# Cross-attention over a short context, with residual and layer norms

A Trainium2 kernel in Tile, and a series of changes to it. Each change is traced through the code, then its result is given.

The kernel folds the text projection, its mean and its variance into one matrix `mu` per context batch, so each 128-row tile of `x` needs one group of matmuls (`project`) for both its scores and its row scale. A software pipeline runs over 64 tiles: `turn` transposes on the vector engine, `score` and `scale_scores` form logits, `exponential` runs on the scalar engine, and `turn_weights`, `apply`, `residual`, `squares` and the norm steps follow some steps later. The keys and values of batches 1 to 3 are made by the generator `prepare`, advanced one `next(steps)` per step. SBUF pools rotate slots by tag, and PSUM is shared by `ps1` (one buffer a tag) and `ps2` (two buffers a tag). Data dependencies between engines are synchronised automatically, and `in_program_order` keeps every engine's instructions in the order in which the code writes them.

## The reference

~~~python
import numpy as np
import jax
import jax.numpy as jnp
def _softmax(x, axis=-1):
    return jax.nn.softmax(x, axis=axis)
def _gelu(x):
    return jax.nn.gelu(x, approximate=True)
def _silu(x):
    return jax.nn.silu(x)
def _sigmoid(x):
    return jax.nn.sigmoid(x)
def _layernorm(x, axis=-1, eps=1e-05):
    m = jnp.mean(x, axis=axis, keepdims=True)
    v = jnp.var(x, axis=axis, keepdims=True)
    return (x - m) / jnp.sqrt(v + eps)
def _scatter_add(tgt, idx, src, axis=0):
    return tgt.at[idx].add(src)
def _segment_sum(src, seg, n):
    return jax.ops.segment_sum(src, seg, n)
kernel_name = 'mk_xattn_seq_d1_seqx_r2_b31990'
def setup_inputs(seed: int=0):
    np.random.seed(seed)
    _w = jnp.asarray
    def _rec_inputs():
        import jax
        import jax.numpy as jnp
        _rk = jax.random.key(seed)
        x = -0.0003929 + 0.9999 * jax.random.normal(jax.random.fold_in(_rk, 1), (4, 2048, 512), jnp.float32)
        _lenS = 2048 - jax.random.randint(jax.random.fold_in(_rk, 7), (4,), 0, max(1, 2048 // 4) + 1, jnp.int32)
        _lenS2 = 77 - jax.random.randint(jax.random.fold_in(_rk, 8), (4,), 0, max(1, 77 // 4) + 1, jnp.int32)
        _ctx_768P = jax.random.normal(jax.random.fold_in(_rk, 11), (4, 16, 384), jnp.float32)
        _ctx_768c = jax.random.dirichlet(jax.random.fold_in(_rk, 511), 0.3 * jnp.ones((16,), jnp.float32), (4, 77))
        _ctx_768t = jnp.einsum('bsk,bkd->bsd', _ctx_768c, _ctx_768P)
        _ctx_768t = _ctx_768t * jax.lax.rsqrt(jnp.mean(jnp.square(_ctx_768t)) + 1e-12) * 0.953939
        ctx_768 = -5.15168e-05 + 0.999825 * (_ctx_768t + 0.3 * jax.random.normal(jax.random.fold_in(_rk, 611), (4, 77, 384), jnp.float32))
        return (x, ctx_768)
    x, ctx_768 = _rec_inputs()
    def _L0_xattn_setup():
        import jax, jax.numpy as jnp
        import numpy as np
        D_TEXT, D_AUDIO, D_HID = (512, 384, 512)
        EPS = 1e-05
        def layer_norm(x, gamma, beta):
            mu = jnp.mean(x, axis=-1, keepdims=True)
            var = jnp.mean(jnp.square(x - mu), axis=-1, keepdims=True)
            return (x - mu) * jax.lax.rsqrt(var + EPS) * gamma + beta
        key = jax.random.key(seed)
        ks = jax.random.split(key, 8)
        B, L, S = (16, 512, 1024)
        def xavier(k, shape):
            bound = np.sqrt(6.0 / (shape[0] + shape[1]))
            return jax.random.uniform(k, shape, jnp.float32, -bound, bound)
        return {'H_l': jax.random.normal(ks[0], (B, L, D_TEXT), jnp.float32), 'H_a': jax.random.normal(ks[1], (B, S, D_AUDIO), jnp.float32), 'W_text': xavier(ks[2], (D_TEXT, D_HID)), 'b_text': jnp.zeros((D_HID,), jnp.float32), 'W_audio': xavier(ks[3], (D_AUDIO, D_HID)), 'b_audio': jnp.zeros((D_HID,), jnp.float32), 'W_out': xavier(ks[4], (D_HID, D_HID)), 'b_out': jnp.zeros((D_HID,), jnp.float32), 'g1': jnp.ones((D_HID,), jnp.float32), 'beta1': jnp.zeros((D_HID,), jnp.float32), 'g2': jnp.ones((D_HID,), jnp.float32), 'beta2': jnp.zeros((D_HID,), jnp.float32), 'g_out': jnp.ones((D_HID,), jnp.float32), 'beta_out': jnp.zeros((D_HID,), jnp.float32)}
    _L0_xattn_all = _L0_xattn_setup()
    _L0_xattn_in = {k: v for k, v in _L0_xattn_all.items() if k in ('W_text', 'b_text', 'W_audio', 'b_audio', 'W_out', 'b_out', 'g1', 'beta1', 'g2', 'beta2', 'g_out', 'beta_out')}
    del _L0_xattn_all
    return {'x': x, 'ctx_768': ctx_768, 'L0_xattn_W_text': _L0_xattn_in['W_text'], 'L0_xattn_b_text': _L0_xattn_in['b_text'], 'L0_xattn_W_audio': _L0_xattn_in['W_audio'], 'L0_xattn_b_audio': _L0_xattn_in['b_audio'], 'L0_xattn_W_out': _L0_xattn_in['W_out'], 'L0_xattn_b_out': _L0_xattn_in['b_out'], 'L0_xattn_g1': _L0_xattn_in['g1'], 'L0_xattn_beta1': _L0_xattn_in['beta1'], 'L0_xattn_g2': _L0_xattn_in['g2'], 'L0_xattn_beta2': _L0_xattn_in['beta2'], 'L0_xattn_g_out': _L0_xattn_in['g_out'], 'L0_xattn_beta_out': _L0_xattn_in['beta_out']}
def reference(x, ctx_768, L0_xattn_W_text, L0_xattn_b_text, L0_xattn_W_audio, L0_xattn_b_audio, L0_xattn_W_out, L0_xattn_b_out, L0_xattn_g1, L0_xattn_beta1, L0_xattn_g2, L0_xattn_beta2, L0_xattn_g_out, L0_xattn_beta_out):
    import jax
    import jax.numpy as jnp
    def _L0_xattn_ref(H_l, H_a, W_text, b_text, W_audio, b_audio, W_out, b_out, g1, beta1, g2, beta2, g_out, beta_out):
        import jax, jax.numpy as jnp
        import numpy as np
        D_TEXT, D_AUDIO, D_HID = (512, 384, 512)
        EPS = 1e-05
        def layer_norm(x, gamma, beta):
            mu = jnp.mean(x, axis=-1, keepdims=True)
            var = jnp.mean(jnp.square(x - mu), axis=-1, keepdims=True)
            return (x - mu) * jax.lax.rsqrt(var + EPS) * gamma + beta
        text_p = jnp.einsum('bld,dh->blh', H_l, W_text) + b_text
        audio_p = jnp.einsum('bsd,dh->bsh', H_a, W_audio) + b_audio
        Q = layer_norm(text_p, g1, beta1)
        K = layer_norm(audio_p, g2, beta2)
        V = audio_p
        scale = 1.0 / np.sqrt(D_HID).astype(np.float32)
        scores = jnp.einsum('blh,bsh->bls', Q, K) * scale
        alpha = jax.nn.softmax(scores, axis=-1)
        H_hyper = jnp.einsum('bls,bsh->blh', alpha, V)
        H_hyper = jnp.einsum('blh,hk->blk', H_hyper, W_out) + b_out
        return layer_norm(H_hyper + H_l, g_out, beta_out)
    x = _L0_xattn_ref(x, ctx_768, L0_xattn_W_text, L0_xattn_b_text, L0_xattn_W_audio, L0_xattn_b_audio, L0_xattn_W_out, L0_xattn_b_out, L0_xattn_g1, L0_xattn_beta1, L0_xattn_g2, L0_xattn_beta2, L0_xattn_g_out, L0_xattn_beta_out)
    return x
_drawn_inputs = setup_inputs
def setup_inputs(seed=0):
    import zlib
    import numpy as np
    out = dict(_drawn_inputs(seed))
    spreads = {'L0_xattn_b_text': (0.0, 0.431),
     'L0_xattn_b_audio': (0.0, 0.1),
     'L0_xattn_b_out': (0.0, 0.1),
     'L0_xattn_g1': (1.0, 0.2),
     'L0_xattn_beta1': (0.0, 0.413),
     'L0_xattn_g2': (1.0, 0.2),
     'L0_xattn_beta2': (0.0, 0.8),
     'L0_xattn_g_out': (1.0, 0.2),
     'L0_xattn_beta_out': (0.0, 0.1)}
    factors = {}
    for name, (base, spread) in spreads.items():
        noise = np.random.default_rng([zlib.crc32(name.encode()), seed]).standard_normal(out[name].shape)
        drawn = base * np.exp(spread * noise) if base else spread * noise
        out[name] = jnp.asarray(drawn.astype(out[name].dtype))
    for name, factor in factors.items():
        out[name] = (out[name] * factor).astype(out[name].dtype)
    return out
~~~

## The kernel

This version passes the check below.

~~~python
import math
from contextlib import ExitStack
import concourse.bass as bass
import concourse.tile as tile
from concourse import mybir
from concourse.masks import make_identity
from concourse._compat import with_exitstack
F32 = mybir.dt.float32
AF = mybir.ActivationFunctionType
ALU = mybir.AluOpType
AX = mybir.AxisListType
P = 128
EPS = 1e-5
def in_program_order(tc):
    last = {}
    for i in tc.nc.cur_bb.bb.instructions:
        if i.engine in last:
            tc.add_manual_dep(
                i,
                last[i.engine],
                mybir.DependencyInfo(mybir.DependencyClass.NoSync, mybir.DependencyReason.DATA),
                reason="program order",
            )
        last[i.engine] = i.name
@with_exitstack
def tile_xattn(
    ctx: ExitStack,
    tc: tile.TileContext,
    x: bass.AP,
    ctx_768: bass.AP,
    w_text: bass.AP,
    b_text: bass.AP,
    w_audio: bass.AP,
    b_audio: bass.AP,
    w_out: bass.AP,
    b_out: bass.AP,
    g1: bass.AP,
    beta1: bass.AP,
    g2: bass.AP,
    beta2: bass.AP,
    g_out: bass.AP,
    beta_out: bass.AP,
    out: bass.AP,
):
    nc = tc.nc
    B, L, D = x.shape
    S, DA = ctx_768.shape[1:]
    H = w_text.shape[1]
    ND, NA, NH = D // P, DA // P, H // P
    T = 4
    NG = L // (T * P)
    scale = 1.0 / math.sqrt(H)
    const = ctx.enter_context(tc.tile_pool(name="const", bufs=1))
    prep = ctx.enter_context(tc.tile_pool(name="prep", bufs=1))
    batch = ctx.enter_context(tc.tile_pool(name="batch", bufs=1))
    xio = ctx.enter_context(tc.tile_pool(name="xio", bufs=4))
    xqs = ctx.enter_context(tc.tile_pool(name="xqs", bufs=2))
    scrap = ctx.enter_context(tc.tile_pool(name="scrap", bufs=1))
    soft = ctx.enter_context(tc.tile_pool(name="soft", bufs=4))
    work = ctx.enter_context(tc.tile_pool(name="work", bufs=3))
    zs = ctx.enter_context(tc.tile_pool(name="zs", bufs=11))
    small = ctx.enter_context(tc.tile_pool(name="small", bufs=14))
    ps1 = ctx.enter_context(tc.tile_pool(name="ps1", bufs=1, space=bass.MemoryType.PSUM))
    ps2 = ctx.enter_context(tc.tile_pool(name="ps2", bufs=2, space=bass.MemoryType.PSUM))
    def bank(tag, name):
        return (ps2 if tag == "h" else ps1).tile([P, 4, P], F32, tag=tag, name=name)
    R = 32
    Q = P // R
    S1 = S + 1
    Y0 = P - S1
    YD = P
    def ypair(name):
        return ps2.tile([P, 8 * P], F32, tag="y", name=name)
    def load(name, shape, src):
        t = const.tile(shape, F32, name=name)
        nc.sync.dma_start(out=t, in_=src)
        return t
    cad = ctx_768.rearrange("b s d -> (b s) d")
    ca = {0: [load("ca0", [S, DA], cad[:S])]}
    wc = const.tile([P, ND, H], F32, name="wc")
    wcd = w_text.rearrange("(k p) h -> p k h", p=P)
    nc.sync.dma_start(out=wc[:, :2], in_=wcd[:, :2])
    nc.sync.dma_start(out=wc[:, 2:], in_=wcd[:, 2:])
    wa = load("wa", [P, NA, H], w_audio.rearrange("(k p) h -> p k h", p=P))
    ba = load("ba", [P, H], b_audio.partition_broadcast(P))
    vec_rows = const.tile([3 * NH, P], F32, name="vec_rows")
    for i, v in enumerate((g1, g2, beta2)):
        nc.sync.dma_start(
            out=vec_rows[i * NH : (i + 1) * NH, :], in_=v.rearrange("(j p) -> j p", p=P)
        )
    bc = load("bc", [P, H], b_text.partition_broadcast(P))
    groups = [(b, g) for b in range(B) for g in range(NG)]
    xs, xq = {}, {}
    def load_x(i):
        if i < len(groups):
            b, g = groups[i]
            t = xio.tile([P, T, D], F32, tag="x", name=f"x_{i}")
            nc.sync.dma_start(
                out=t,
                in_=x[b, g * T * P : (g + 1) * T * P, :].rearrange("(t p) d -> p t d", p=P),
            )
            xs[i] = t
    def spread_x(i):
        if i < len(groups):
            t = xqs.tile([P, Q, T, P], F32, tag="xq", name=f"xq_{i}")
            for a in range(Q):
                src = xs[i][a * R : (a + 1) * R].rearrange("j t (k q i) -> j q (t k) i", q=Q, i=R)
                for q in range(Q):
                    nc.sync.dma_start(
                        out=t[q * R : (q + 1) * R, a].rearrange("j t (k i) -> j (t k) i", i=R),
                        in_=src[:, q],
                    )
            xq[i] = t
    load_x(0)
    spread_x(0)
    be1 = load("be1", [P, H], beta1.partition_broadcast(P))
    wo = load("wo", [P, NH, H], w_out.rearrange("(k p) h -> p k h", p=P))
    bo = load("bo", [P, H], b_out.partition_broadcast(P))
    load_x(1)
    spread_x(1)
    ca[1] = [
        load(f"ca{r}", [min(P, B * S - r), DA], cad[r : min(r + P, B * S)]) for r in range(S, B * S, P)
    ]
    go = load("go", [P, H], g_out.partition_broadcast(P))
    beo = load("beo", [P, H], beta_out.partition_broadcast(P))
    ident = const.tile([P, P], F32, name="ident")
    make_identity(nc, ident)
    mhalf = const.tile([P, T], F32, name="mhalf")
    nc.gpsimd.memset(mhalf, -0.5)
    warm = const.tile([P, T], F32, name="warm")
    nc.scalar.activation(warm, mhalf, AF.Exp)
    pw = [ypair(f"wct_ps_{i}") for i in range(2)]
    def keep_warm(n):
        for i in range(n):
            nc.tensor.transpose(pw[1][:, (i % 4) * P : (i % 4 + 1) * P], ident, ident)
    def rsqrt(dst, v):
        nc.gpsimd.tensor_tensor(dst, v, mhalf[: v.shape[0], : v.shape[1]], ALU.pow)
    wct = const.tile([P, NH, D], F32, name="wct")
    bct = const.tile([P, NH, P], F32, name="bct")
    be1t = const.tile([P, NH, P], F32, name="be1t")
    vec = const.tile([P, 3 * NH], F32, name="vec")
    mu = [const.tile([P, ND, S1 + D], F32, name=f"mu_{i}") for i in range(2)]
    made, later = {}, {}
    def flat(t):
        return t.rearrange("p k q -> p (k q)")
    def prepare(batches, last_columns):
        b0, nb = batches[0], len(batches)
        in_slots = not last_columns
        N = nb * S
        N1 = N + last_columns
        blocks = [slice(r, min(r + P, N)) for r in range(0, N, P)]
        va, kn, mvs, krs = [], [], [], []
        def keyed_tile(name, chunks, n):
            t = prep.tile([P, chunks * (B - 1) * S], F32, name=f"{name}_{b0}", tag=name)
            return t[:, : chunks * n].rearrange("p (k n) -> p k n", n=n)
        cat = keyed_tile("cat", NA, N)
        vat = keyed_tile("vat", NH, N)
        kt = keyed_tile("kt", NH, N)
        kg = keyed_tile("kg", NH, N1)
        def turned_rows(rows, src, tag):
            n = rows.stop - rows.start
            pt = bank("prep" if in_slots or tag == "vat" else "et", f"{tag}_ps_{b0}_{rows.start}")
            for k in range(src.shape[1] // P):
                nc.tensor.transpose(
                    pt[:, k, :n], src[:n, k * P : (k + 1) * P], ident[:n, :n]
                )
            return pt[:, : src.shape[1] // P, :n]
        def product(rows, keys, weights, tag, m):
            n = rows.stop - rows.start
            pv = flat(bank("prep" if in_slots else "h", f"{tag}_ps_{b0}_{rows.start}"))
            for k in range(m):
                nc.tensor.matmul(
                    pv[:n, :],
                    lhsT=keys[:, k, rows],
                    rhs=weights[:, k, :],
                    start=(k == 0),
                    stop=(k == m - 1),
                )
            return pv[:n, :]
        for i, rows in enumerate(blocks):
            pt = turned_rows(rows, ca[b0][i], "cat")
            yield
            nc.scalar.copy(cat[:, :, rows], pt)
        yield
        def statistics(i, pv):
            n = pv.shape[0]
            va.append(prep.tile([P, H], F32, name=f"va_{b0}_{i}", tag=f"va{i}"))
            nc.vector.tensor_tensor(va[i][:n], pv, ba[:n], ALU.add)
            st = prep.tile([P, 6], F32, name=f"kst_{b0}_{i}", tag=f"kst{i}")
            nc.vector.bn_stats(st[:n], va[i][:n])
            mvs.append(prep.tile([P, 2], F32, name=f"kmv_{b0}_{i}", tag=f"kmv{i}"))
            nc.vector.bn_aggr(mvs[i][:n], st[:n])
            krs.append(prep.tile([P, 1], F32, name=f"kr_{b0}_{i}", tag=f"kr{i}"))
            nc.vector.tensor_scalar_add(krs[i][:n], mvs[i][:n, 1:2], EPS)
            rsqrt(krs[i][:n], krs[i][:n])
        def normed(i, n):
            kn.append(prep.tile([P, H], F32, name=f"kn_{b0}_{i}", tag=f"kn{i}"))
            nc.vector.tensor_scalar(
                kn[i][:n], va[i][:n], mvs[i][:n, 0:1], krs[i][:n], ALU.subtract, ALU.mult
            )
        for i, rows in enumerate(blocks):
            pv = product(rows, cat, wa, "va", NA)
            yield
            if i:
                normed(i - 1, P)
            statistics(i, pv)
        yield
        normed(len(blocks) - 1, pv.shape[0])
        for i, rows in enumerate(blocks):
            pt = turned_rows(rows, va[i], "vat")
            yield
            nc.scalar.copy(vat[:, :, rows], pt)
            pt = turned_rows(rows, kn[i], "kt")
            yield
            if last_columns:
                nc.vector.tensor_copy(kg[:, :, N:N1], bct[:, :, 0:1])
            for j in range(NH):
                nc.scalar.activation(
                    kt[:, j, rows],
                    pt[:, j, :],
                    AF.Identity,
                    scale=vec[:, NH + j : NH + j + 1],
                    bias=vec[:, 2 * NH + j : 2 * NH + j + 1],
                )
                nc.vector.tensor_scalar(
                    kg[:, j, rows], kt[:, j, rows], vec[:, j : j + 1], None, ALU.mult
                )
        yield
        per = min(ND, 4 * P // N1)
        for k0 in range(0, ND, per):
            pm = flat(bank("prep" if in_slots else "h", f"m_ps_{b0}_{k0}"))
            for k in range(k0, min(k0 + per, ND)):
                c = (k - k0) * N1
                for j in range(NH):
                    nc.tensor.matmul(
                        pm[:, c : c + N1],
                        lhsT=wct[:, j, k * P : (k + 1) * P],
                        rhs=kg[:, j, :],
                        start=(j == 0),
                        stop=(j == NH - 1),
                    )
            yield
            ks = slice(k0, min(k0 + per, ND))
            pm = pm[:, : per * N1].rearrange("p (k n) -> p k n", n=N1)
            for i, b in enumerate(batches):
                if b > 1:
                    later[b] = later.get(b) or batch.tile([P, ND, S], F32, name=f"m_{b}", tag=f"m{b}")
                m = later[b] if b > 1 else mu[b][:, :, :S]
                nc.scalar.copy(m[:, ks, :], pm[:, :, i * S : (i + 1) * S])
            if last_columns:
                nc.scalar.mul(mu[b0][:, ks, S:S1], pm[:, :, N:N1], 2.0)
        uws = [batch.tile([P, 2, S1], F32, name=f"uw_{b}", tag=f"uw{b}") for b in batches]
        vws = [batch.tile([P, H], F32, name=f"vw_{b0}_{i}", tag=f"vw{b0}_{i}") for i in range(len(blocks))]
        pu = flat(bank("prep", f"uw_ps_{b0}"))
        for i, (rows, keys, n) in enumerate(((bct, kg, N1), (be1t, kt, N))):
            for j in range(NH):
                nc.tensor.matmul(
                    pu[:, i * N1 : i * N1 + n],
                    lhsT=rows[:, j, :],
                    rhs=keys[:, j, :],
                    start=(j == 0),
                    stop=(j == NH - 1),
                )
        if nb == 1:
            by_batch = [vws[0][:S]]
        else:
            by_batch = [vws[0][:S]] + [
                batch.tile([S, H], F32, name=f"vw_{b}", tag=f"vwb{b}") for b in batches[1:]
            ]
        for b, uw, vw in zip(batches, uws, by_batch):
            made[b] = mu[b % 2], uw, vw
        yield
        for i, uw in enumerate(uws):
            for v in range(2):
                nc.vector.tensor_copy(uw[:, v, :S], pu[:, v * N1 + i * S : v * N1 + (i + 1) * S])
        if last_columns:
            nc.vector.tensor_scalar_add(uws[0][:, 0, S:], pu[:, N:N1], H * EPS)
        else:
            for uw in uws:
                nc.vector.tensor_copy(uw[:, 0, S:], made[0][1][:, 0, S:])
        for i, rows in enumerate(blocks):
            pv = product(rows, vat, wo, "vw", NH)
            yield
            nc.vector.tensor_tensor(vws[i][: pv.shape[0]], pv, bo[: pv.shape[0]], ALU.add)
        if nb > 1:
            for i, vw in list(enumerate(by_batch))[1:]:
                lo, hi = i * S, (i + 1) * S
                for r, rows in enumerate(blocks):
                    a, z = max(lo, rows.start), min(hi, rows.stop)
                    if a < z:
                        nc.sync.dma_start(
                            out=vw[a - lo : z - lo], in_=vws[r][a - rows.start : z - rows.start]
                        )
    NT = len(groups) * T
    turned = {}
    def turn(n):
        i, t = divmod(n, T)
        if n < NT:
            xt = work.tile([P, ND, P], F32, name=f"xt_{n}", tag="xt")
            nc.vector.transpose(
                xt.rearrange("p k (a j) -> p a k j", j=R),
                xq[i][:, :, t].rearrange("p a (k i) -> p a k i", i=R),
            )
            turned[n] = xt
    END = NT - 12
    CATCH_UP = (56, 58, 60, 62)
    NORMS = [1, 1, 1, 2] * 3
    batches, start = [], 0
    for size in [T] * (END // T) + [2] * 4 + [1] * 4:
        batches.append(range(start, start + size))
        start += size
    batch_of = {n: tiles for tiles in batches for n in tiles}
    def by_vector(n):
        return n % T == T - 1 or n >= NT - 2
    def applies(n):
        return 2 if n >= NT or n in CATCH_UP else 1
    def norms(n):
        if n < END:
            return bool(to_norm) and to_norm[0] % T == n % T
        return NORMS[n - END] if n - END < len(NORMS) else 2
    ys, state, kept = {}, {}, []
    class Batch:
        def __init__(self, tiles):
            f, self.tiles, self.m = tiles[0], tiles, len(tiles)
            self.uw, self.vw = made[groups[f // T][0]][1:]
            self.w = kept[0][:, groups[f // T][0], :S] if kept else self.uw[:, 1, :S]
            self.e = soft.tile([P, T, S1], F32, name=f"e_{f}", tag="e")
            def columns(name):
                return small.tile([P, T], F32, name=f"{name}_{f}", tag=name)
            self.ss, self.rs, self.mx, self.inv = map(columns, ("ss", "rs", "mx", "inv"))
            self.sz, self.sq, self.ro, self.nm = map(columns, ("sz", "sq", "ro", "nm"))
            self.z = {}
    def of(n):
        tiles = batch_of[n]
        f = tiles[0]
        if f not in state:
            state[f] = Batch(tiles)
        return state[f], slice(n - f, n - f + 1)
    def project(n, due):
        mub = made[groups[n // T][0]][0]
        xt = turned.pop(n)
        y = ypair(f"y_{n}")
        for k in reversed(range(ND)):
            w = S1 + min(k + 1, ND - 1) * P
            nc.tensor.matmul(
                y[:, Y0 : Y0 + w],
                lhsT=xt[:, k, :],
                rhs=mub[:, k, :w],
                start=(k == ND - 1),
                stop=(k == 0),
            )
            if k == ND - 1:
                nc.tensor.matmul(
                    y[:, Y0 + w : Y0 + w + P],
                    lhsT=xt[:, k, :],
                    rhs=mub[:, k, w : w + P],
                    start=True,
                    stop=True,
                )
                for s in due:
                    turn_weights(s, 0, s.m)
        ys[n] = y
    def score(n):
        i, t = divmod(n, T)
        y = ys.pop(n)
        s, c = of(n)
        e = s.e[:, n - s.tiles[0], :]
        nc.vector.tensor_tensor(e, y[:, Y0:YD], s.uw[:, 0, :], ALU.add)
        junk = scrap.tile([P, D], F32, name=f"junk_{n}", tag="junk")
        nc.vector.tensor_tensor_reduce(
            out=junk,
            in0=y[:, YD : YD + D],
            in1=xs[i][:, t, :],
            scale=1.0,
            scalar=e[:, S:S1],
            op0=ALU.mult,
            op1=ALU.add,
            accum_out=s.ss[:, c],
        )
    def row_scale(s):
        rs = s.rs[:, : s.m]
        nc.gpsimd.tensor_scalar(rs, s.ss[:, : s.m], H * EPS, None, ALU.max)
        rsqrt(rs, rs)
    def scale_scores(s):
        for q in range(s.m):
            e = s.e[:, q, :S]
            nc.vector.scalar_tensor_tensor(
                e, e, s.rs[:, q : q + 1], s.w, ALU.mult, ALU.add
            )
        nc.vector.tensor_reduce(s.mx[:, : s.m], s.e[:, : s.m, :S], AX.X, ALU.max, negate=True)
    def exponential(s):
        for q in range(s.m):
            c = slice(q, q + 1)
            e = s.e[:, q, :S]
            nc.scalar.activation(e, e, AF.Exp, bias=s.mx[:, c], accum_out=s.inv[:, c])
    def turn_weights(s, a, z):
        f = s.tiles[0]
        if a == 0:
            s.et = soft.tile([S, T, P], F32, name=f"et_{f}", tag="et")
        pe = bank("et", f"et_ps_{f}_{a}")
        for q in range(a, z):
            nc.tensor.transpose(pe[:S, q, :], s.e[:, q, :S], ident)
        nc.scalar.copy(s.et[:, a:z, :], pe[:S, a:z, :])
    def apply(n):
        s, c = of(n)
        s.h = getattr(s, "h", {})
        s.h[n] = flat(bank("h", f"h_{n}"))
        nc.tensor.matmul(
            s.h[n], lhsT=s.et[:, n - s.tiles[0], :], rhs=s.vw, start=True, stop=True
        )
    def residual(n):
        i, t = divmod(n, T)
        s, c = of(n)
        if n == s.tiles[0]:
            nc.vector.reciprocal(s.inv[:, : s.m], s.inv[:, : s.m])
        z = s.z[n] = zs.tile([P, H], F32, name=f"z_{n}", tag="z")
        nc.vector.scalar_tensor_tensor(
            z, s.h.pop(n), s.inv[:, c], xs[i][:, t, :], ALU.mult, ALU.add, accum_out=s.sz[:, c]
        )
    def squares(n):
        s, c = of(n)
        junk = scrap.tile([P, H], F32, name=f"sqj_{n}", tag="sqj")
        nc.scalar.activation(
            junk, s.z[n], AF.Square, bias=s.sz[:, c], scale=-float(H), accum_out=s.sq[:, c]
        )
    def deviations(n):
        s, c = of(n)
        m = s.m
        nc.scalar.mul(s.nm[:, :m], s.sz[:, :m], -1.0 / H)
        nc.gpsimd.tensor_scalar(
            s.ro[:, :m], s.sq[:, :m], float(H) ** -3, EPS, ALU.mult, ALU.add
        )
        rsqrt(s.ro[:, :m], s.ro[:, :m])
    def store(n):
        rows = out.rearrange("b l d -> (b l) d")
        nc.sync.dma_start(out=rows[n * P : (n + 1) * P, :], in_=of(n)[0].z[n])
    def norm_on_vector(n):
        s, c = of(n)
        z = s.z[n]
        nc.vector.scalar_tensor_tensor(z, z, s.nm[:, c], go, ALU.add, ALU.mult)
        nc.vector.scalar_tensor_tensor(z, z, s.ro[:, c], beo, ALU.mult, ALU.add)
        store(n)
    def norm_shift(s):
        f = s.tiles[0]
        s.no = small.tile([P, T], F32, name=f"no_{f}", tag="no")
        nc.vector.tensor_tensor(s.no[:, : s.m], s.nm[:, : s.m], s.ro[:, : s.m], ALU.mult)
    def norm_elsewhere(n):
        s, c = of(n)
        z = s.z[n]
        if not hasattr(s, "no"):
            norm_shift(s)
        nc.scalar.activation(z, z, AF.Identity, bias=s.no[:, c], scale=s.ro[:, c])
        yield
        nc.gpsimd.tensor_tensor(z, z, go, ALU.mult)
        nc.gpsimd.tensor_tensor(z, z, beo, ALU.add)
        store(n)
        yield
    steps = prepare([0], 1)
    keep_warm(12)
    next(steps)
    keep_warm(24)
    next(steps)
    next(steps)
    nmean = const.tile([P, ND], F32, name="nmean")
    for k in range(ND):
        nc.vector.tensor_reduce(nmean[:, k : k + 1], wc[:, k, :], AX.X, ALU.add)
        nc.vector.tensor_scalar_mul(nmean[:, k : k + 1], nmean[:, k : k + 1], -1.0 / H)
        if k % 2:
            nc.scalar.activation(
                wc[:, k, :], wc[:, k, :], AF.Identity, bias=nmean[:, k : k + 1], scale=1.0
            )
        else:
            nc.vector.tensor_scalar(wc[:, k, :], wc[:, k, :], nmean[:, k : k + 1], None, ALU.add)
    for j in range(NH):
        pt = pw[j % 2][:, (j // 2) * D : (j // 2 + 1) * D]
        for k in range(ND):
            nc.tensor.transpose(
                pt[:, k * P : (k + 1) * P], wc[:, k, j * P : (j + 1) * P], ident
            )
        if j == 1:
            next(steps)
        (nc.vector.tensor_copy if j % 2 else nc.scalar.copy)(wct[:, j, :], pt)
    pt = bank("h", "vec_ps")
    nc.tensor.transpose(pt[:, 0, : 3 * NH], vec_rows, ident[: 3 * NH, : 3 * NH])
    nc.vector.tensor_copy(vec, pt[:, 0, : 3 * NH])
    bmean = const.tile([P, 1], F32, name="bmean")
    nc.vector.tensor_reduce(bmean, bc, AX.X, ALU.add)
    nc.vector.tensor_scalar_mul(bmean, bmean, 1.0 / H)
    nc.vector.tensor_scalar(bc, bc, bmean, None, ALU.subtract)
    next(steps)
    pg = [ypair(f"g_ps_{i}") for i in range(2)]
    def gram(k):
        n = (k + 1) * P
        p = pg[k % 2][:, (k // 2) * D : (k // 2) * D + n]
        for j in range(NH):
            nc.tensor.matmul(
                p,
                lhsT=wct[:, j, k * P : (k + 1) * P],
                rhs=wct[:, j, :n],
                start=(j == 0),
                stop=(j == NH - 1),
            )
        u = mu[0][:, k, S1 : S1 + n]
        if k:
            nc.scalar.mul(u[:, : n - P], p[:, : n - P], 2.0)
        nc.vector.tensor_copy(u[:, n - P :], p[:, n - P :])
        nc.gpsimd.tensor_copy(mu[1][:, k, S1 : S1 + n], u)
    for k in range(ND - 1):
        gram(k)
    next(steps)
    for src, dst, f in ((bc, bct, 1.0), (be1, be1t, scale)):
        pt = bank("h", "rows_ps")
        for j in range(NH):
            nc.tensor.transpose(pt[:, j, :], src[:, j * P : (j + 1) * P], ident)
        nc.scalar.mul(dst, pt, f)
    next(steps)
    gram(ND - 1)
    turn(0)
    turn(1)
    next(steps)
    next(steps)
    at = {tiles[-1]: tiles for tiles in batches}
    to_apply, applied, to_norm, on_vector = [], [], [], []
    W_KEPT = 20
    def keep_w():
        kept.append(bank("prep", "w_ps"))
        for b in range(B):
            nc.scalar.copy(kept[0][:, b, :S], made[b][1][:, 1, :S])
    def ended(n, short):
        tiles = at.get(n, ())
        return [state[tiles[0]]] if tiles and (len(tiles) < T) == short else []
    n = 0
    while n < NT or applied or to_apply or to_norm or on_vector or n < NT + 3:
        i, t = divmod(n, T)
        if n < NT:
            b, g = groups[i]
            if t == 0:
                load_x(i + 2)
            if t == 2:
                spread_x(i + 2)
            if n == 2:
                steps = prepare(list(range(1, B)), 0)
                nc.gpsimd.tensor_copy(mu[1][:, :, S:S1], mu[0][:, :, S:S1])
            if t == 1 and g == 1 and b + 1 in later:
                nc.gpsimd.tensor_copy(mu[(b + 1) % 2][:, :, :S], later[b + 1])
        if n < NT:
            project(n, ended(n - 2, True))
        else:
            for s in ended(n - 2, True):
                turn_weights(s, 0, s.m)
        for s in ended(n - 2, True):
            to_apply += s.tiles
        if 0 < n <= NT:
            score(n - 1)
        ready = to_norm[: norms(n)]
        del to_norm[: len(ready)]
        elsewhere = [q for q in ready if not by_vector(q)]
        on_vector += [q for q in ready if by_vector(q)]
        elsewhere = [norm_elsewhere(q) for q in elsewhere]
        for p in elsewhere:
            next(p)
        scored = ended(n - 1, True) + ended(n - 1, False)
        for s in scored:
            row_scale(s)
        for p in elsewhere:
            next(p)
        if n == W_KEPT:
            keep_w()
        else:
            next(steps, None)
        turn(n + 2)
        for q in applied:
            residual(q)
        for s in scored:
            scale_scores(s)
        past, applied = applied, to_apply[: applies(n)]
        del to_apply[: len(applied)]
        for q in applied:
            apply(q)
        for s in ended(n - 2, False):
            turn_weights(s, 0, T // 2)
            to_apply += s.tiles[: T // 2]
        for s in ended(n - 3, False):
            turn_weights(s, T // 2, T)
            to_apply += s.tiles[T // 2 :]
        for q in past:
            squares(q)
        for s in scored:
            exponential(s)
        for q in past:
            if q == batch_of[q][-1]:
                deviations(q)
                to_norm.extend(batch_of[q])
        for q in on_vector[: 1 if n < NT else 2]:
            norm_on_vector(q)
            on_vector.remove(q)
        n += 1
    in_program_order(tc)
_INS = ["x", "ctx_768"] + [
    "L0_xattn_" + n
    for n in (
        "W_text", "b_text", "W_audio", "b_audio", "W_out", "b_out",
        "g1", "beta1", "g2", "beta2", "g_out", "beta_out",
    )
]
_OUTS = [((4, 2048, 512), "float32")]
def kernel(**inputs):
    import numpy as _np
    import concourse.bacc as _bacc
    import concourse.tile as _tile
    from concourse import mybir as _mybir
    from concourse.bass_utils import run_bass_kernel_spmd as _run
    nc = _bacc.Bacc("TRN2", target_bir_lowering=False, num_devices=1)
    arrays, args = {}, []
    for name in _INS:
        a = _np.ascontiguousarray(inputs[name])
        arrays[f"in_{name}_dram"] = a
        args.append(nc.dram_tensor(f"in_{name}_dram", a.shape, _mybir.dt.from_np(a.dtype), kind="ExternalInput").ap())
    for i, (shape, dtype) in enumerate(_OUTS):
        dt = _mybir.dt.from_np(_np.dtype(dtype))
        args.append(nc.dram_tensor(f"out_{i}_dram", shape, dt, kind="ExternalOutput").ap())
    with _tile.TileContext(nc) as tc:
        tile_xattn(tc, *args)
    r = _run(nc, [arrays], core_ids=[0])
    got = tuple(r.results[0][f"out_{i}_dram"] for i in range(len(_OUTS)))
    return got[0]
~~~

## The check

Each version is built for the chip and then run in the instruction-level simulator with its race detector on. The run must end, and the outputs must be finite and agree with the reference within bounds. A version can fail by a data race (a PSUM bank conflict among them), a semaphore race, a deadlock, NaN or inf, wrong values, a read of memory that it has not written, or a refusal by the build. The simulator fills memory that was never written with NaN and refuses most reads of bytes that still belong to an earlier tile. Tile gives a tile its slot at its first write; tiles of one tag take their slots in the order in which the code first writes them, while other ready work may be reordered; a deadlock over slots is found when the kernel is built.

## Change 1, to the kernel above

~~~diff
--- before.py
+++ after.py
@@ -53,13 +53,13 @@
     const = ctx.enter_context(tc.tile_pool(name="const", bufs=1))
     prep = ctx.enter_context(tc.tile_pool(name="prep", bufs=1))
     batch = ctx.enter_context(tc.tile_pool(name="batch", bufs=1))
-    xio = ctx.enter_context(tc.tile_pool(name="xio", bufs=4))
+    xio = ctx.enter_context(tc.tile_pool(name="xio", bufs=5))
     xqs = ctx.enter_context(tc.tile_pool(name="xqs", bufs=2))
     scrap = ctx.enter_context(tc.tile_pool(name="scrap", bufs=1))
     soft = ctx.enter_context(tc.tile_pool(name="soft", bufs=4))
     work = ctx.enter_context(tc.tile_pool(name="work", bufs=3))
-    zs = ctx.enter_context(tc.tile_pool(name="zs", bufs=11))
-    small = ctx.enter_context(tc.tile_pool(name="small", bufs=14))
+    zs = ctx.enter_context(tc.tile_pool(name="zs", bufs=14))
+    small = ctx.enter_context(tc.tile_pool(name="small", bufs=10))
     ps1 = ctx.enter_context(tc.tile_pool(name="ps1", bufs=1, space=bass.MemoryType.PSUM))
     ps2 = ctx.enter_context(tc.tile_pool(name="ps2", bufs=2, space=bass.MemoryType.PSUM))
     def bank(tag, name):
@@ -77,7 +77,7 @@
         return t
     cad = ctx_768.rearrange("b s d -> (b s) d")
     ca = {0: [load("ca0", [S, DA], cad[:S])]}
-    wc = const.tile([P, ND, H], F32, name="wc")
+    wc = xqs.tile([P, ND, T, P], F32, tag="xq", name="wc").rearrange("p k t c -> p k (t c)")
     wcd = w_text.rearrange("(k p) h -> p k h", p=P)
     nc.sync.dma_start(out=wc[:, :2], in_=wcd[:, :2])
     nc.sync.dma_start(out=wc[:, 2:], in_=wcd[:, 2:])
@@ -112,17 +112,17 @@
                     )
             xq[i] = t
     load_x(0)
-    spread_x(0)
     be1 = load("be1", [P, H], beta1.partition_broadcast(P))
     wo = load("wo", [P, NH, H], w_out.rearrange("(k p) h -> p k h", p=P))
     bo = load("bo", [P, H], b_out.partition_broadcast(P))
+    spread_x(0)
     load_x(1)
-    spread_x(1)
     ca[1] = [
         load(f"ca{r}", [min(P, B * S - r), DA], cad[r : min(r + P, B * S)]) for r in range(S, B * S, P)
     ]
     go = load("go", [P, H], g_out.partition_broadcast(P))
     beo = load("beo", [P, H], beta_out.partition_broadcast(P))
+    spread_x(1)
     ident = const.tile([P, P], F32, name="ident")
     make_identity(nc, ident)
     mhalf = const.tile([P, T], F32, name="mhalf")
~~~

The change gives `xio` five buffers, `zs` fourteen and `small` ten, places `wc` in an `xq` slot of `xqs` instead of `const`, and issues `spread_x(0)` and `spread_x(1)` later among the loads. Two things are to be checked: whether all the SBUF pools together fit in a partition's usable bytes, and whether `spread_x(1)` can wait for `wc`'s last reader without holding back a load that reader needs.

With each tile padded to 32 bytes a partition, the printed tiles need 63,616 bytes in `const` without `wc`, 22,304 in `prep`, 15,296 in `batch`, 5 × 8,192 in `xio`, 2 × 8,192 in `xqs`, 4,096 in `scrap`, 13,184 in `soft`, 6,144 in `work` and 14 × 2,048 in `zs`, together 210,656. `small` has nine tags, from `ss` to `no`, of 32 bytes and ten buffers each: 2,880 bytes. The Trainium skill, page "SBUF — State Buffer", gives about 208 KiB usable per partition, 212,992 bytes. `small` is the last SBUF pool entered, and no more than 2,336 bytes remain for it. The sum, 213,536, does not fit.

`spread_x(1)` writes the third `xq` tile, so it waits for the transposes that read `wc`. Those transposes, and what stands ahead of them on their engines, use the loads `ca0`, `wc`, `wa` and `ba`, all queued on `nc.sync` before `spread_x(1)`. That wait closes no circle. The fault is space alone, and allocation stops at `small`.

Verdict: the build refuses it.

Result: the version was refused by the build.

~~~text
ValueError: Not enough space for pool "small" with 2.8125 kb per partition, max_allocated=0 in MemoryType.SB. There was 2.125 kb per partition left
  Pool allocated at kernel.py:62
  line 623, in kernel: tile_xattn(tc, *args)
~~~

## Change 2, to the kernel above

~~~diff
--- before.py
+++ after.py
@@ -53,7 +53,7 @@
     const = ctx.enter_context(tc.tile_pool(name="const", bufs=1))
     prep = ctx.enter_context(tc.tile_pool(name="prep", bufs=1))
     batch = ctx.enter_context(tc.tile_pool(name="batch", bufs=1))
-    xio = ctx.enter_context(tc.tile_pool(name="xio", bufs=4))
+    xio = ctx.enter_context(tc.tile_pool(name="xio", bufs=5))
     xqs = ctx.enter_context(tc.tile_pool(name="xqs", bufs=2))
     scrap = ctx.enter_context(tc.tile_pool(name="scrap", bufs=1))
     soft = ctx.enter_context(tc.tile_pool(name="soft", bufs=4))
@@ -77,7 +77,7 @@
         return t
     cad = ctx_768.rearrange("b s d -> (b s) d")
     ca = {0: [load("ca0", [S, DA], cad[:S])]}
-    wc = const.tile([P, ND, H], F32, name="wc")
+    wc = xqs.tile([P, ND, T, P], F32, tag="xq", name="wc").rearrange("p k t c -> p k (t c)")
     wcd = w_text.rearrange("(k p) h -> p k h", p=P)
     nc.sync.dma_start(out=wc[:, :2], in_=wcd[:, :2])
     nc.sync.dma_start(out=wc[:, 2:], in_=wcd[:, 2:])
@@ -112,17 +112,17 @@
                     )
             xq[i] = t
     load_x(0)
-    spread_x(0)
     be1 = load("be1", [P, H], beta1.partition_broadcast(P))
     wo = load("wo", [P, NH, H], w_out.rearrange("(k p) h -> p k h", p=P))
     bo = load("bo", [P, H], b_out.partition_broadcast(P))
+    spread_x(0)
     load_x(1)
-    spread_x(1)
     ca[1] = [
         load(f"ca{r}", [min(P, B * S - r), DA], cad[r : min(r + P, B * S)]) for r in range(S, B * S, P)
     ]
     go = load("go", [P, H], g_out.partition_broadcast(P))
     beo = load("beo", [P, H], beta_out.partition_broadcast(P))
+    spread_x(1)
     ident = const.tile([P, P], F32, name="ident")
     make_identity(nc, ident)
     mhalf = const.tile([P, T], F32, name="mhalf")
~~~

The change gives `xio` a fifth buffer, places `wc` in an `xq` slot of `xqs` instead of `const`, and issues `spread_x(0)` and `spread_x(1)` later among the loads. Two things are to be checked: whether every load that the readers of `wc` depend on is queued ahead of `spread_x(1)`, which takes `wc`'s slot, and whether the SBUF pools together still fit in a partition.

`xqs` has two slots, first written by `wc`, then `xq_0`, then `xq_1`. The 16 DMAs of `spread_x(1)` therefore wait until the 16 transposes of `wc` into `pw` are done. The Trainium skill, page "DMA: Bandwidth & Descriptors", puts such a wait on the issuing sequencer, so everything later on `nc.sync` waits too. Queued ahead are 34 DMAs: every initial load, both `x` groups and `spread_x(0)`.

The centring of `wc` reads `wc` and `nmean`, which is made from `wc`. Ahead of the transposes PE needs `ident`, `ca0` and `wa`; `statistics`, called at `j == 1`, needs `ba` and `mhalf`. None of these waits for a DMA behind `spread_x(1)`. The next DMA on the queue is `load_x(2)` in the main loop, and `xq[1]` is first read by `turn(4)` at step 2, so no circle forms.

`wc` and an `xq` tile are both 8,192 bytes. `const` loses 8,192 bytes and `xio` gains 8,192, while `xqs` stays at 16,384. The pools' tiles sum to 208,544 bytes, under the limit of about 208 KiB.

Verdict: it passes the check.

Result: the version passed the check.

## Change 3, on top of change 2

~~~diff
--- before.py
+++ after.py
@@ -58,8 +58,8 @@
     scrap = ctx.enter_context(tc.tile_pool(name="scrap", bufs=1))
     soft = ctx.enter_context(tc.tile_pool(name="soft", bufs=4))
     work = ctx.enter_context(tc.tile_pool(name="work", bufs=3))
-    zs = ctx.enter_context(tc.tile_pool(name="zs", bufs=11))
-    small = ctx.enter_context(tc.tile_pool(name="small", bufs=14))
+    zs = ctx.enter_context(tc.tile_pool(name="zs", bufs=13))
+    small = ctx.enter_context(tc.tile_pool(name="small", bufs=10))
     ps1 = ctx.enter_context(tc.tile_pool(name="ps1", bufs=1, space=bass.MemoryType.PSUM))
     ps2 = ctx.enter_context(tc.tile_pool(name="ps2", bufs=2, space=bass.MemoryType.PSUM))
     def bank(tag, name):
~~~

The change raises `zs` from eleven buffers to thirteen and lowers `small` from fourteen to ten. Two things are to be checked: whether each tag in `small` has its columns of ten batches earlier released, in program order, before a new batch first writes them, the short closing batches included, and whether the two extra `z` tiles fit in the SBUF left per partition.

The 64 tiles form 21 batches: thirteen of four, four of two and four of one. In a batch of four starting at tile f, for f up to 40, `score(f)` first writes `ss` at step f+1, the deviations come at step f+10, and the norms at f+12 to f+15 read `ro`, `nm` and `no` last. The other eight tags are first written in step f+1 or later.

With ten buffers, batch j takes the columns of batch j−10. For a batch of four starting at 4j those were last read at step 4j−25, well before 4j+1. Batches 13 to 19 start writing at steps 53, 55, 57, 59, 61, 62 and 63, and batches 3 to 9 finished at 27, 31 and so on up to 51. Batch 20, tile 63, starts at step 64; batch 10, tiles 40 to 43, is normed at steps 52 to 55. Every wait points back in program order.

Two more `z` tiles add 4,096 bytes and four fewer sets of nine 32-byte columns remove 1,152. The total goes from 208,544 to 211,488 bytes, under about 208 KiB.

Verdict: it passes the check.

Result: the version passed the check.

## Change 4, on top of change 3

~~~diff
--- before.py
+++ after.py
@@ -167,7 +167,7 @@
             return pt[:, : src.shape[1] // P, :n]
         def product(rows, keys, weights, tag, m):
             n = rows.stop - rows.start
-            pv = flat(bank("prep" if in_slots else "h", f"{tag}_ps_{b0}_{rows.start}"))
+            pv = flat(bank("h", f"{tag}_ps_{b0}_{rows.start}"))
             for k in range(m):
                 nc.tensor.matmul(
                     pv[:n, :],
@@ -228,7 +228,7 @@
         yield
         per = min(ND, 4 * P // N1)
         for k0 in range(0, ND, per):
-            pm = flat(bank("prep" if in_slots else "h", f"m_ps_{b0}_{k0}"))
+            pm = flat(bank("h", f"m_ps_{b0}_{k0}"))
             for k in range(k0, min(k0 + per, ND)):
                 c = (k - k0) * N1
                 for j in range(NH):
@@ -251,7 +251,7 @@
                 nc.scalar.mul(mu[b0][:, ks, S:S1], pm[:, :, N:N1], 2.0)
         uws = [batch.tile([P, 2, S1], F32, name=f"uw_{b}", tag=f"uw{b}") for b in batches]
         vws = [batch.tile([P, H], F32, name=f"vw_{b0}_{i}", tag=f"vw{b0}_{i}") for i in range(len(blocks))]
-        pu = flat(bank("prep", f"uw_ps_{b0}"))
+        pu = flat(bank("xt", f"uw_ps_{b0}"))
         for i, (rows, keys, n) in enumerate(((bct, kg, N1), (be1t, kt, N))):
             for j in range(NH):
                 nc.tensor.matmul(
@@ -302,18 +302,21 @@
                 xq[i][:, :, t].rearrange("p a (k i) -> p a k i", i=R),
             )
             turned[n] = xt
-    END = NT - 12
-    CATCH_UP = (56, 58, 60, 62)
-    NORMS = [1, 1, 1, 2] * 3
+    LAST = [3, 2, 2, 1]
+    END = NT - sum(LAST)
+    APPLIES = {52: 2, 56: 2, 58: 2, 60: 2, 61: 0, 62: 2, 64: 1, 66: 0, 67: 1}
+    NORMS = [1, 1, 2, 2, 1, 1, 1, 1, 1, 2, 1, 2, 3]
+    BY_VECTOR = (55, 58, 59, 61, 62, 63)
+    VECTOR_NORMS = {57: 2, 61: 0, 64: 0, 68: 1, 69: 0}
     batches, start = [], 0
-    for size in [T] * (END // T) + [2] * 4 + [1] * 4:
+    for size in [T] * (END // T) + LAST:
         batches.append(range(start, start + size))
         start += size
     batch_of = {n: tiles for tiles in batches for n in tiles}
     def by_vector(n):
-        return n % T == T - 1 or n >= NT - 2
+        return n % T == T - 1 if n < END else n in BY_VECTOR
     def applies(n):
-        return 2 if n >= NT or n in CATCH_UP else 1
+        return APPLIES.get(n, 1 + (n >= NT))
     def norms(n):
         if n < END:
             return bool(to_norm) and to_norm[0] % T == n % T
@@ -591,7 +594,7 @@
             if q == batch_of[q][-1]:
                 deviations(q)
                 to_norm.extend(batch_of[q])
-        for q in on_vector[: 1 if n < NT else 2]:
+        for q in on_vector[: VECTOR_NORMS.get(n, 1 + (n >= NT))]:
             norm_on_vector(q)
             on_vector.remove(q)
         n += 1
~~~

The change puts the `product` and `m_ps` tiles of every `prepare` call under tag `h`, moves `uw_ps` to tag `xt`, and rewrites the schedule of the closing tiles. Two things are to be checked: whether the two `h` buffers are always released in program order between `prepare` and `apply`, and whether the tags of `ps1` and `ps2` together fit in PSUM's eight banks.

Inside a step `next(steps)` first evacuates the `prepare` tile of the previous step and then writes its own. Then `residual` reads the `h` tiles of the previous step, and only then does `apply` write new ones. The second `prepare` runs at steps 2 to 18, where `applies(n)` is 1, so each first write finds one of the two `h` buffers free. In the closing steps at most two tiles are applied, and both their residuals stand ahead of the next `apply`. The `h` order holds.

A `bank` tile is `[P, 4, P]` in F32, 2,048 bytes. The Trainium skill, page "PSUM — Partial Sum Buffer", gives eight banks of 2 KiB per partition. `ps1` now has three tags with one buffer each: `prep`, still used by `turned_rows` and `keep_w`, `et`, and the new `xt`. That is three banks. `ps2` holds two `h` tiles, two banks, and two `y` tiles of `[P, 8 * P]`, 4,096 bytes or two banks each: six in all. `ps2` is entered after `ps1` and finds five banks for its six. Nine banks are asked of eight.

Verdict: the build refuses it.

Result: the version was refused by the build.

~~~text
ValueError: Not enough space for pool "ps2" with 12 kb per partition, max_allocated=0 in MemoryType.PSUM. There was 5 banks left
  Pool allocated at kernel.py:64
  line 626, in kernel: tile_xattn(tc, *args)
~~~

## Change 5, on top of change 3

~~~diff
--- before.py
+++ after.py
@@ -302,18 +302,21 @@
                 xq[i][:, :, t].rearrange("p a (k i) -> p a k i", i=R),
             )
             turned[n] = xt
-    END = NT - 12
-    CATCH_UP = (56, 58, 60, 62)
-    NORMS = [1, 1, 1, 2] * 3
+    LAST = [3, 2, 2, 1]
+    END = NT - sum(LAST)
+    APPLIES = {52: 2, 56: 2, 58: 2, 60: 2, 61: 0, 62: 2, 64: 1, 66: 0, 67: 1}
+    NORMS = [1, 1, 2, 2, 1, 1, 1, 1, 1, 2, 1, 2, 3]
+    BY_VECTOR = (55, 58, 59, 61, 62, 63)
+    VECTOR_NORMS = {57: 2, 61: 0, 64: 0, 68: 1, 69: 0}
     batches, start = [], 0
-    for size in [T] * (END // T) + [2] * 4 + [1] * 4:
+    for size in [T] * (END // T) + LAST:
         batches.append(range(start, start + size))
         start += size
     batch_of = {n: tiles for tiles in batches for n in tiles}
     def by_vector(n):
-        return n % T == T - 1 or n >= NT - 2
+        return n % T == T - 1 if n < END else n in BY_VECTOR
     def applies(n):
-        return 2 if n >= NT or n in CATCH_UP else 1
+        return APPLIES.get(n, 1 + (n >= NT))
     def norms(n):
         if n < END:
             return bool(to_norm) and to_norm[0] % T == n % T
@@ -591,7 +594,7 @@
             if q == batch_of[q][-1]:
                 deviations(q)
                 to_norm.extend(batch_of[q])
-        for q in on_vector[: 1 if n < NT else 2]:
+        for q in on_vector[: VECTOR_NORMS.get(n, 1 + (n >= NT))]:
             norm_on_vector(q)
             on_vector.remove(q)
         n += 1
~~~

The change regroups the closing tiles into batches of three, two, two and one, and sets by table how many are applied and normed per step and on which engine. Two things are to be checked: whether every tile is applied, normed and stored exactly once before the loop ends, and whether each `residual` finds a `z` slot whose earlier tile is stored by instructions ahead of it.

Batches of four now run through tile 55, followed by 56–58, 59–60, 61–62 and 63. From step 52 the tiles applied are 46 and 47, then 48 at 54, 49 at 55, 50 and 51 at 56, 52 and 53 at 58, 54 at 59, 55 and 56 at 60, 57 and 58 at 62, 59 at 63, 60 at 64, 61 and 62 at 65, and 63 at 67.

Deviations extend `to_norm` at steps 53, 57, 61, 63, 65, 66 and 68, always ahead of the pops that need them. `NORMS` sums to 19, which takes tiles 44 to 62 over steps 56 to 68; 63 follows at 69. `on_vector` keeps 62 and 63 until step 70 and keeps the loop alive, so each tile is stored once.

`zs` has 13 buffers, so `residual(n)` takes the slot of `z_{n-13}`. In steady state that is step n+7 against a store at n−1. The closest pairs are `residual(56)` at 61 against `z_43` at 55, 58 at 63 against 45 at 57, and 59 at 64 against 46 at 58. Every store stands ahead.

Verdict: it passes the check.

Result: the version passed the check.
